# A change to a kernel

A Trainium2 kernel in raw Bass. Each change is traced through the code before it is run; then its result is given, and at the end why.

## The inputs

From the reference program:

~~~python
kernel_name = 'mk_adaln_d2_jaxref_r4_f7faf7'
~~~

The reference program's inputs, by name, type and shape:

~~~text
L0_attn_x: float32 [8, 512, 256]
L0_attn_Wqkv: float32 [768, 256]
L0_attn_Wproj: float32 [256, 256]
L0_attn_bproj: float32 [256]
L0_ffn_centroids: float32 [8, 256]
L0_ffn_ln_g: float32 [8, 256]
L0_ffn_ln_b: float32 [8, 256]
L0_ffn_w1: float32 [8, 1024, 256]
L0_ffn_b1: float32 [8, 1024]
L0_ffn_w2: float32 [8, 256, 1024]
L0_ffn_b2: float32 [8, 256]
L0_c: float32 [8, 256]
L0_wmod: float32 [256, 1536]
L1_attn_Wq: float32 [256, 256]
L1_attn_Wk: float32 [256, 256]
L1_attn_Wv: float32 [256, 256]
L1_attn_Wfc: float32 [256, 256]
L1_ffn_Wg: float32 [256, 8]
L1_ffn_W1: float32 [8, 256, 512]
L1_ffn_W2: float32 [8, 512, 256]
L1_c: float32 [8, 256]
L1_wmod: float32 [256, 1536]
~~~

## The kernel

This version passes the check below. Parts that the changes do not touch are left out, as marked.

~~~python
from contextlib import ExitStack
import numpy as np
import concourse.bass as bass
from concourse import mybir
ALU = mybir.AluOpType
ACT = mybir.ActivationFunctionType
AX = mybir.AxisListType
F32 = mybir.dt.float32
I32 = mybir.dt.int32
U32 = mybir.dt.uint32
P = 128
B, S, D = 8, 512, 256
T = B * S
NT = T // P
TB = S // P
C = D // P
H, HD = 16, 16
E = 8
F0, F1 = 1024, 512
NTILE = NT + E - 1
# ... lines 21 to 28 left out
    before = (p[:, None] < p[None, :])
# ... lines 30 to 39 left out
def two_layer_kernel(nc, a, dbg=None):
    ctx = ExitStack()
    with ctx:
        def sbuf(name, cols, dt=F32):
            return ctx.enter_context(nc.sbuf_tensor(name, [P, cols], dt))
        def sem(name):
            return ctx.enter_context(nc.semaphore(name))
        x = sbuf("x", NT * D)
        rows = sbuf("rows", NT * D)
        wlo = sbuf("wlo", 16384)
        whi = sbuf("whi", 16384)
# ... lines 51 to 53 left out
        slot_i = sbuf("slot_i", NT, I32)
        weight = sbuf("weight", NT)
# ... lines 56 to 60 left out
        small = sbuf("small", 96)
# ... lines 62 to 64 left out
        idx = [sbuf(f"idx{i}", 1, I32) for i in range(2)]
        psall = ctx.enter_context(nc.psum_tensor("psall", [P, 8 * 512], F32))
        ps = [psall[:, i * 512:(i + 1) * 512] for i in range(8)]
        x3 = x[:, :].rearrange("p (t d) -> p t d", d=D)
# ... lines 69 to 72 left out
        ident, before, ones, blocks = (cst[:, i * P:(i + 1) * P] for i in range(4))
# ... lines 74 to 85 left out
        slots_in = nc.dram_tensor("slots_in", [NTILE * P, D], F32).ap()
        slots_out = nc.dram_tensor("slots_out", [NTILE * P, D], F32).ap()
        s_x, s_cst, s_w1, s_w2, s_wa, s_modbc = (sem(n) for n in ("s_x", "s_cst", "s_w1", "s_w2", "s_wa", "s_modbc"))
        s_zero, s_scat, s_l1w, s_bias = (sem(n) for n in ("s_zero", "s_scat", "s_l1w", "s_bias"))
        class Chain:
            def __init__(self, eng, name):
                self.eng, self.sem, self.base, self.n, self.off = eng, sem(name), 0, 0, 0
            def put(self, ins):
                ins.then_inc(self.sem, 1)
                self.n += 1
                return ins
            def sync(self):
                self.eng.wait_ge(self.sem, self.off + (self.base + self.n))
            def do(self, ins):
                self.put(ins)
                self.sync()
            def loop(self, i, per):
                self.base, self.n, self.off, self.per = self.base + self.n, 0, i * per, per
            def end(self, times):
                assert self.n == self.per, f"marks in the body: {self.n}, not {self.per}"
                self.base, self.n, self.off = self.base + self.n * times, 0, 0
        def settle(eng):
            eng.nop(nofuse=True)
        def bc_mid(ap, n):
            return ap.unsqueeze(1).broadcast_to([ap.shape[0], n, ap.shape[1]])
        def bc_last(ap, n):
            return ap.unsqueeze(2).broadcast_to([ap.shape[0], ap.shape[1], n])
        cv = Carve(whi)
        wmod = cv(2 * C * 6 * D).rearrange("p (l c n) -> p l c n", l=2, c=C)
        cT = cv(2 * C * B)
        sgm = cv(2 * C * B)
# ... lines 117 to 123 stand in the diff
            @block.sync
            def _(eng):
                eng.dma_start(cT, a["cT"]).then_inc(s_c, 16)
# ... lines 127 to 139 stand in the diff
                eng.activation(sgm, cT, ACT.Exp, scale=-1.0).then_inc(s_e, 1)
            @block.vector
            def _(eng):
                ch = Chain(eng, "s_v0")
                eng.memset(zeros, 0.0).then_inc(s_z, 1)
# ... lines 145 to 147 left out
                ch.do(eng.tensor_scalar(sgm, sgm, 1.0, None, ALU.add))
                ch.do(eng.reciprocal(sgm, sgm))
                eng.tensor_tensor(cT, cT, sgm, ALU.mult).then_inc(s_sc, 1)
                eng.wait_ge(s_mm, 1)
                for n in range(6):
                    ch.put(eng.tensor_copy(mr[0:B, n * 512:(n + 1) * 512], ps[n][0:B, :]))
                ch.put(eng.tensor_copy(modT[:, :], ps[6][:, 0:2 * 12 * B]))
                ch.sync()
                for part in (CA, CB):
                    ch.put(eng.tensor_scalar(mr3[0:B, :, part, :], mr3[0:B, :, part, :], 1.0, None, ALU.add))
                    ch.put(eng.tensor_scalar(modT4[:, :, 2 * part:2 * part + 2, :],
                                             modT4[:, :, 2 * part:2 * part + 2, :], 1.0, None, ALU.add))
                ga3, gs3 = (g[0:B, :].rearrange("p (l d) -> p l d", l=2) for g in (g_abs, g_sgn))
# ... lines 161 to 166 left out
                eng.memset(small[:, 0:1], 0.0).then_inc(s_mr, 1)
            @block.tensor
            def _(eng):
                eng.wait_ge(s_sc, 1)
                c4 = cT.rearrange("p (l c b) -> p l c b", l=2, c=C)
                for l in range(2):
                    for n in range(3):
                        for c in range(C):
                            eng.matmul(ps[3 * l + n][0:B, :], c4[:, l, c, :], wmod[:, l, c, n * 512:(n + 1) * 512],
                                       start=c == 0, stop=c == C - 1)
                    for j in range(12):
                        for c in range(C):
                            last = eng.matmul(ps[6][:, (l * 12 + j) * B:(l * 12 + j + 1) * B],
                                              wmod[:, l, c, j * P:(j + 1) * P], c4[:, l, c, :],
                                              start=c == 0, stop=c == C - 1)
                last.then_inc(s_mm, 1)
        cv = Carve(whi)
# ... lines 184 to 206 left out
        def load_modbc(eng, parts):
            for n, (l, j) in enumerate(parts):
                eng.dma_start(modbc[:, :, n, :],
                              mod_rows4[:, l, j, :].unsqueeze(0).broadcast_to([P, B, D])).then_inc(s_modbc, 16)
        names = "mv1 rs1 n nT hT q eq phiq kv ek phik kvo kvm att o oT oTc pr pa mv2 rs2 h mv3 rs3 n2 hTT hTc aff key gh gx"
        ev = {n: sem("a_" + n) for n in names.split()}
        def run(eng, stages, ch=None, per=0):
            def step(s):
                for lag, stage in stages:
                    if not isinstance(s, int) or 0 <= s - lag < B:
                        stage(s - lag)
            step(0)
            step(1)
            with eng.Fori(2, B) as s:
                if ch:
                    ch.loop(s - 2, per)
                step(s)
                if ch:
                    ch.end(B - 2)
            step(B)
            step(B + 1)
        def wait_prev(eng, s, b, per=1):
            if not (isinstance(b, int) and b == 0):
                eng.wait_ge(s, b * per)
        with nc.Block() as block:
            @block.sync
            def _(eng):
                eng.dma_start(wqkv, a["wqkv0"]).then_inc(s_wa, 16)
                eng.dma_start(wproj, a["wproj0"]).then_inc(s_wa, 16)
# ... lines 236 to 241 stand in the diff
            def _(eng):
                ch = Chain(eng, "s_va")
                eng.wait_ge(s_x, 16)
                eng.wait_ge(s_cst, 16)
                def xk(b):
                    return [x3[:, bass.ds(b * TB + k, 1), :].rearrange("p o d -> p (o d)") for k in range(TB)]
                def mb(b, j):
                    return modbc[:, bass.ds(b, 1), j, :].broadcast_to([P, TB, D])
                def then(b, name, ins):
                    ins.then_inc(ev[name], 1)
                    eng.wait_ge(ev[name], b + 1)
                def moments(b, which, tiles):
                    st_, mv_, _ = stat_sets[which - 1]
                    settle(eng)
                    for k, ap in enumerate(tiles):
                        last = eng.bn_stats(st_[:, 6 * k:6 * k + 6], ap)
                    ch.do(last)
                    settle(eng)
                    for k in range(TB):
                        last = eng.bn_aggr(mv_[:, 2 * k:2 * k + 2], st_[:, 6 * k:6 * k + 6])
                    last.then_inc(ev[f"mv{which}"], 1)
                def normalize(b, which, outs, ins):
# ... lines 264 to 271 left out
                def norm_x(b):
                    wait_prev(eng, ev["nT"], b)
                    normalize(b, 1, [n3[:, k, :] for k in range(TB)], xk(b)).then_inc(ev["n"], 1)
# ... lines 275 to 280 left out
                def phi_k(b, tiles):
                    for k in tiles:
                        eng.wait_ge(ev["ek"], b * TB + (k + 1))
                        ch.do(eng.tensor_scalar(fk3[:, k, :], fk3[:, k, :], 1.0, None, ALU.min))
                        eng.scalar_tensor_tensor(fk3[:, k, :], ps[k % 2][:, 0:D], 0.0, fk3[:, k, :], ALU.max, ALU.add).then_inc(ev["phik"], 1)
                def mask_kv(b):
                    eng.wait_ge(ev["kvo"], b + 1)
                    wait_prev(eng, ev["att"], b)
                    for c in range(C):
                        eng.tensor_tensor(kvm[c][:, 0:P], ps[2 + c][:, 0:P], blocks, ALU.mult)
                        last = eng.tensor_scalar(kvm[c][:, P:PW], head_of, ps[2 + c][:, P:P + 1], None, ALU.mult)
                    last.then_inc(ev["kvm"], 1)
                def divide(b):
# ... lines 294 to 296 left out
                    out = fk.rearrange("p (k c h d) -> p c k h d", k=TB, c=C, d=HD)
                    for c in range(C):
                        last = eng.tensor_scalar(dens[:, c], att[:, c, :, P:PW], ATT_EPS, None, ALU.add)
                    ch.do(last)
                    ch.do(eng.reciprocal(den_sb, den_sb))
                    for c in range(C):
                        last = eng.tensor_tensor(out[:, c], att[:, c, :, 0:P].rearrange("p k (h d) -> p k h d", d=HD),
                                                 dens[:, c].unsqueeze(3).broadcast_to([P, TB, PH, HD]), ALU.mult)
# ... lines 305 to 310 stand in the diff
                    ch.do(eng.tensor_tensor(h3, h3, mb(b, 0), ALU.mult))
                    xb = x3[:, bass.ds(b * TB, TB), :]
                    ch.do(eng.tensor_tensor(xb, xb, h3, ALU.add))
                def stats_sum(b):
                    moments(b, 2, xk(b))
                def norm_h(b):
                    _, mv_, rs_ = stat_sets[1]
                    c1, s1 = (modbc[:, bass.ds(b, 1), j, :].rearrange("p o d -> p (o d)") for j in (1, 2))
                    eng.wait_ge(ev["rs2"], b + 1)
                    for k, xt in enumerate(xk(b)):
                        last = eng.scalar_tensor_tensor(h3[:, k, :], xt, mv_[:, 2 * k:2 * k + 1], c1, ALU.subtract, ALU.mult)
                    ch.do(last)
                    for k in range(TB):
                        last = eng.scalar_tensor_tensor(h3[:, k, :], h3[:, k, :], rs_[:, k:k + 1], s1, ALU.mult, ALU.add)
                    then(b, "h", last)
                    moments(b, 3, [h3[:, k, :] for k in range(TB)])
                def norm_rows(b):
                    normalize(b, 3, [rows3[:, bass.ds(b * TB + k, 1), :].rearrange("p o d -> p (o d)") for k in range(TB)],
                              [h3[:, k, :] for k in range(TB)]).then_inc(ev["n2"], 1)
                def keep_scores(b):
# ... lines 331 to 338 stand in the diff
            @block.gpsimd
            def _(eng):
                eng.wait_ge(s_modbc, 64)
                def add_h(b):
                    eng.wait_ge(ev["n2"], b + 1)
                    eng.wait_ge(ev["hTT"], b + 1)
                    eng.tensor_tensor(h3, h3, modbc[:, bass.ds(b, 1), 3, :].broadcast_to([P, TB, D]), ALU.mult).then_inc(ev["gh"], 1)
                    eng.wait_ge(ev["gh"], b + 1)
                    xb = x3[:, bass.ds(b * TB, TB), :]
                    eng.tensor_tensor(xb, xb, h3, ALU.add).then_inc(ev["gx"], 1)
                run(eng, [(2, add_h)])
            @block.scalar
            def _(eng):
                eng.preload_act_table_set("natural_log_exp_and_others")
                s_ln = [sem(f"a_ln{i}") for i in range(3)]
                def rstd_of(which):
                    _, mv_, rs_ = stat_sets[which - 1]
                    def stage(b):
                        eng.wait_ge(ev[f"mv{which}"], b + 1)
                        var = mv_.rearrange("p (k s) -> p k s", s=2)[:, :, 1]
                        eng.activation(rs_, var, ACT.Ln, bias=eps_t[:, :]).then_inc(s_ln[which - 1], 1)
                        eng.wait_ge(s_ln[which - 1], b + 1)
                        eng.activation(rs_, rs_, ACT.Exp, scale=-0.5).then_inc(ev[f"rs{which}"], 1)
# ... lines 362 to 376 left out
                def keep_kv(tiles):
                    def stage(b):
                        for k in tiles:
                            eng.wait_ge(ev["kv"], b * TB + (k + 1))
                            if k == 0:
                                wait_prev(eng, ev["kvo"], b)
                                wait_prev(eng, ev["oT"], b)
                            eng.activation(vs4[:, k, :, 0:P], ps[k % 2][:, D:2 * D].rearrange("p (c n) -> p c n", c=C), ACT.Copy)
                            eng.activation(fk3[:, k, :], ps[k % 2][:, 0:D], ACT.Exp).then_inc(ev["ek"], 1)
# ... lines 386 to 400 left out
            def _(eng):
                eng.wait_ge(s_cst, 16)
                eng.wait_ge(s_wa, 64)
# ... lines 404 to 412 left out
                def turn(src, at, ready, done, freed):
                    def stage(b):
                        eng.wait_ge(ev[ready], b + 1)
                        freed(b)
                        for k in range(TB):
                            for c in range(C):
                                last = eng.transpose(ps[at + c][:, k * P:(k + 1) * P], src[:, k, c * P:(c + 1) * P], ident)
                        last.then_inc(ev[done], 1)
# ... lines 421 to 461 left out
        cv = Carve(whi)
        onehot, eqx, rank, tt, incl, tmp = (cv(NT * E) for _ in range(6))
        gtx, thr_b, sel = (cv(NT * E) for _ in range(3))
        mx, amin, anyt = cv(NT), cv(NT), cv(NT)
# ... lines 466 to 482 left out
        def choose(eng, ch):
# ... lines 484 to 486 left out
            ch.do(eng.tensor_reduce(amin, te(eqx), AX.X, ALU.min))
            return eng.tensor_tensor(te(onehot), bc_mid(iota_e, NT), bc_last(amin, E), ALU.is_equal)
        def place(eng, ch):
            prefix_dve(eng, ch)
            total = incl.rearrange("p (e t) -> p e t", e=E)[:, :, NT - 1]
            ch.do(eng.tensor_scalar(cnt_i, total, float(P - 1), None, ALU.add))
            ch.do(eng.tensor_scalar(cnt_i, cnt_i, 7, None, ALU.arith_shift_right))
            ch.do(eng.tensor_copy(tiles_f, cnt_i))
            ch.do(eng.tensor_tensor_scan(tiles_incl, ones[:, 0:E], tiles_f, 0.0, ALU.mult, ALU.add))
            ch.do(eng.tensor_tensor(tiles_f, tiles_incl, tiles_f, ALU.subtract))
            ch.do(eng.tensor_scalar(tiles_f, tiles_f, float(P), None, ALU.mult))
            ch.do(eng.tensor_tensor(te(rank), te(rank), bc_mid(tiles_f, NT), ALU.add))
            ch.do(eng.tensor_tensor(rank, rank, onehot, ALU.mult))
            ch.do(eng.tensor_reduce(amin, te(rank), AX.X, ALU.add))
            ch.put(eng.tensor_copy(slot_i[:, :], amin))
            ch.do(eng.tensor_tensor(te(cmp), bc_last(tile_no, E), bc_mid(tiles_incl, NTILE + 1), ALU.is_ge))
            ch.do(eng.tensor_reduce(texp_f, te(cmp), AX.X, ALU.add))
            ch.put(eng.tensor_scalar(tile_expert[:, :], texp_f, float(E - 1), None, ALU.min))
            ch.sync()
        def scatter_rows(eng, first):
            for t in range(NT):
                eng.indirect_dma_start(slots_in, bass.IndirectOffsetOnAxis(slot_i[:, t:t + 1].bitcast(U32), 0), rows3[:, t, :], None,
# ... lines 509 to 515 stand in the diff
                choose(eng, ch).then_inc(p_one, 1)
                eng.wait_ge(p_pre, 1)
                place(eng, ch)
                eng.memset(small[:, 0:1], 0.0).then_inc(p_plan, 1)
                eng.wait_ge(p_exp, 1)
                ch.do(eng.tensor_scalar(weight[:, :], weight[:, :], 1.0, None, ALU.add))
                ch.do(eng.reciprocal(weight[:, :], weight[:, :]))
            @block.scalar
            def _(eng):
                eng.wait_ge(p_one, 1)
                eng.activation(weight[:, :], mx, ACT.Exp, scale=-1.0).then_inc(p_exp, 1)
            @block.tensor
            def _(eng):
                eng.wait_ge(p_one, 1)
                prefix_pe(eng, onehot).then_inc(p_pre, 1)
            @block.gpsimd
            def _(eng):
                eng.wait_ge(p_plan, 1)
                scatter_rows(eng, 0)
        class Tile:
            def __init__(self, i, at):
                self.j, self.par, self.pairs = i * 2 + at, at % 2, i + at // 2
# ... lines 538 to 540 left out
        def pipeline(eng, stages, head, count=NTILE):
# ... lines 542 to 553 left out
        def expert_stage(tag, cv, w_up, w_down, nf, prep_in, hidden_act, finish, waits):
# ... lines 555 to 560 left out
            e_ = {n: sem(f"{tag}_{n}") for n in "tin inT up hid tr act dn out".split()}
            s_in = [sem(f"{tag}_in{i}") for i in range(2)]
            s_st = [sem(f"{tag}_st{i}") for i in range(2)]
# ... lines 564 to 566 left out
            head = 6
            def expert_of(eng, t):
                return eng.value_load(tile_expert[0:1, bass.ds(t.j, 1)], min_val=0, max_val=E - 1)
            with nc.Block() as block:
                @block.sync
                def _(eng):
                    waits(eng, "sync")
                    def load(t):
                        if t.after(2):
                            eng.wait_ge(e_["tin"], t.j - 1)
                        eng.dma_start(xin[t.par], in_d[bass.ds(t.j, 1)].rearrange("o p d -> p (o d)")).then_inc(s_in[t.par], 16)
                    pipeline(eng, [(0, load)], head)
                @block.gpsimd
                def _(eng):
                    def store(t):
                        eng.wait_ge(e_["out"], t.j + 1)
                        eng.dma_start(out_d[bass.ds(t.j, 1)].rearrange("o p d -> p (o d)"), fout[t.par]).then_inc(s_st[t.par], 16)
                    pipeline(eng, [(3, store)], head)
                    for par in range(2):
                        eng.wait_ge(s_st[par], 16 * ((NTILE + 1 - par) // 2))
# ... lines 587 to 626 left out
                def _(eng):
                    waits(eng, "scalar")
                    def act_in(t):
                        e = expert_of(eng, t)
                        eng.wait_ge(e_["tin"], t.j + 1)
                        if t.after(2):
                            eng.wait_ge(e_["up"], t.j - 1)
                        settle(eng)
                        prep_in(eng, e, inT[t.par], b_in).then_inc(e_["inT"], 1)
                    def act_hidden(t):
                        e = expert_of(eng, t)
                        eng.wait_ge(e_["tr"], t.j + 1)
                        if t.after(2):
                            eng.wait_ge(e_["dn"], t.j - 1)
                        settle(eng)
                        hidden_act(eng, e, hidT[t.par], b_tr).then_inc(e_["act"], 1)
                    pipeline(eng, [(0, act_in), (2, act_hidden)], head)
                @block.vector
                def _(eng):
                    waits(eng, "vector")
                    def copy_hidden(t):
                        eng.wait_ge(e_["up"], t.j + 1)
                        if t.after(2):
                            eng.wait_ge(e_["tr"], t.j - 1)
                        for n in range(nbank):
                            last = eng.tensor_copy(hid[t.par][:, n * 512:(n + 1) * 512], b_up[n][:, :])
                        last.then_inc(e_["hid"], 1)
                    def out_rows(t):
                        e = expert_of(eng, t)
                        eng.wait_ge(e_["dn"], t.j + 1)
                        if t.after(2):
                            eng.wait_ge(s_st[t.par], t.pairs * 16)
                        finish(eng, e, fout[t.par], b_dn[t.par]).then_inc(e_["out"], 1)
                    pipeline(eng, [(1, copy_hidden), (3, out_rows)], head)
        cv = Carve(rows)
        g0T = cv(C * E).rearrange("p (c e) -> p c e", c=C)
        be0T = cv(C * E).rearrange("p (c e) -> p c e", c=C)
        b1T = cv(F0 // P * E).rearrange("p (f e) -> p f e", e=E)
# ... lines 665 to 671 stand in the diff
                eng.dma_start(b2bc, a["b2"].unsqueeze(0).broadcast_to([P, E, D])).then_inc(s_bias, 16)
            else:
# ... lines 674 to 680 stand in the diff
                                      scale=g0T[:, c, bass.ds(e, 1)], bias=be0T[:, c, bass.ds(e, 1)])
            return last
        def relu0(eng, e, dst, banks):
            for f in range(F0 // P):
                last = eng.activation(dst[:, f * P:(f + 1) * P], banks[f // 4][:, (f % 4) * P:(f % 4 + 1) * P], ACT.Relu,
                                      bias=b1T[:, f, bass.ds(e, 1)])
            return last
        def finish0(eng, e, dst, bank):
            return eng.tensor_tensor(dst, bank[:, 0:D], b2bc[:, bass.ds(e, 1), :].rearrange("p o d -> p (o d)"), ALU.add)
        expert_stage("f0", cv, wlo[:, :].rearrange("p (e c n) -> p e c n", e=E, c=C),
                     whi[:, :].rearrange("p (e f n) -> p e f n", e=E, n=D), F0 // P, prep0, relu0, finish0, waits0)
        GR = P // 8
        cv = Carve(whi)
        modbc = cv(B * 4 * D).rearrange("p (b j d) -> p b j d", b=B, d=D)
# ... lines 695 to 701 left out
        cw = Carve(wlo)
        qk16 = [cw(4 * 8 * P).rearrange("p (n t) -> p n t", n=4 * 8) for _ in range(2)]
        qg = [cw(H * P).rearrange("p (t h) -> p t h", t=P) for _ in range(2)]
        h1s, h1T, tmp1, tmp2 = cw(D), cw(D), cw(D), cw(D)
        vp = [cw(GR * (HD + 1)).rearrange("p (g n) -> p g n", g=GR) for _ in range(2)]
        sc = [cw(GR * 32).rearrange("p (g n) -> p g n", n=32) for _ in range(2)]
        fin = [vs[:, 0:D], vs[:, D:2 * D]]
        vrow, orow = vs[:, 2 * D:3 * D], vs[:, 3 * D:4 * D]
        oc = extra[:, 0:D].rearrange("p (g d) -> p g d", g=GR)
        ln1, ln2 = ([(small[:, o:o + 6], small[:, o + 6:o + 8], small[:, o + 8:o + 9]) for o in at] for at in ((0, 9), (18, 27)))
        mx1, rs1 = small[:, 64:80], small[:, 80:96]
        b_s = psall[:, 0:4 * 512].rearrange("p (g n) -> p g n", g=GR)
        b_qk, b_turn, b_o, b_v = ps[4], ps[5], ps[6], ps[7]
        b_pv = b_o[:, 0:GR * (HD + 1)].rearrange("p (g n) -> p g n", g=GR)
# ... lines 716 to 718 left out
        v_d = nc.dram_tensor("v_turn", [NT, P, D], F32).ap()
        o_d = [nc.dram_tensor(f"o_turn{i}", [P, D], F32).ap() for i in range(2)]
        class Token:
            def __init__(self, i, at):
                self.t, self.par, self.pairs, self.b = i * 4 + at, at % 2, i * 2 + at // 2, i + at // 4
                self.static = isinstance(i, int)
            def after(self, n):
                return not self.static or self.t >= n
            def wait(self, eng, s, ahead):
# ... lines 728 to 747 stand in the diff
        s_gat = [sem(f"s_gat{i}") for i in range(2)]
        s_qst, s_qld, s_vld, s_ost, s_old = (sem(n) for n in ("s_qst", "s_qld", "s_vld", "s_ost", "s_old"))
        s_vone, s_ebz = sem("s_vone"), sem("s_ebz")
        with nc.Block() as block:
            @block.sync
            def _(eng):
                eng.dma_start(wqkv1, a["wqkv1"]).then_inc(s_wa, 16)
                eng.dma_start(wfc, a["wfc"]).then_inc(s_wa, 16)
                eng.dma_start(wg, a["wg"]).then_inc(s_wa, 16)
                eng.dma_start(mask, a["mask"]).then_inc(s_wa, 16)
                load_modbc(eng, [(0, GB), (1, GA), (1, CB), (1, SB_)])
                def store_qkv(t):
                    eng.wait_ge(c_["qke"], t.t + 1)
                    eng.dma_start(qk_d[t.par].rearrange("(c p) t -> p c t", p=P), qkT.rearrange("p (c t) -> p c t", c=4)).then_inc(s_qst, 16)
                    settle(eng)
                    eng.dma_start(v_d[bass.ds(t.t, 1)].rearrange("o p d -> (o p) d"), vrow).then_inc(s_qst, 16)
                def load_qk(t):
                    eng.wait_ge(s_qst, t.t * 32 + 32)
                    settle(eng)
                    t.wait(eng, c_["ss"], -2)
                    eng.dma_start(qk16[t.par][0:HD], qk_d[t.par].rearrange("(n d) t -> d n t", d=HD)).then_inc(s_qld, 16)
# ... lines 769 to 776 left out
                def store_o(t):
                    eng.wait_ge(c_["oc"], t.t + 1)
                    eng.dma_start(o_d[t.par].rearrange("(g t) (h d) -> (t h) g d", g=GR, d=HD), oc).then_inc(s_ost, 16)
# ... lines 780 to 784 left out
                token_pipeline(eng, [(8, store_o), (8, load_o), (6, load_v), (2, store_qkv), (2, load_qk)])
            @block.gpsimd
            def _(eng):
                eng.memset(vp[0][:, :, HD:HD + 1], 1.0)
                eng.memset(vp[1][:, :, HD:HD + 1], 1.0).then_inc(s_vone, 1)
                eng.memset(ebd[0], 0.0)
                eng.memset(ebd[1], 0.0).then_inc(s_ebz, 1)
                eng.wait_ge(s_wa, 128)
                def gather(t):
                    if t.after(2):
                        eng.wait_ge(c_["f"], t.t - 1)
                    eng.tensor_copy(idx[t.par][:, :], slot_i[:, bass.ds(t.t, 1)]).then_inc(c_["gi"], 1)
                    eng.wait_ge(c_["gi"], t.t + 1)
                    settle(eng)
                    eng.indirect_dma_start(fin[t.par], None, slots_out, bass.IndirectOffsetOnAxis(idx[t.par][:, :].bitcast(U32), 0),
                                           bounds_check=NTILE * P - 1, oob_is_err=False).then_inc(s_gat[t.par], 16)
                def mask_scores(t):
                    eng.wait_ge(c_["comp"], t.t + 1)
                    s3 = sc[t.par]
                    eng.tensor_tensor(s3, s3, bc_mid(mask, GR), ALU.add).then_inc(c_["msk"], 1)
# ... lines 805 to 837 stand in the diff
                        eng.wait_ge(c_["nT"], t.t)
                    eng.tensor_scalar(n1, xt(t), ln1[t.par][1][:, 0:1], ln1[t.par][2], ALU.subtract, ALU.mult).then_inc(c_["n"], 1)
                def norm2(t):
                    eng.wait_ge(c_["rs2"], t.t + 1)
# ... lines 842 to 849 stand in the diff
                    settle(eng)
                    eng.tensor_copy(key3[:, bass.ds(t.t, 1), :].rearrange("p o e -> p (o e)"), b_lg).then_inc(c_["key"], 1)
# ... lines 852 to 858 stand in the diff
                    if t.after(2):
                        eng.wait_ge(c_["pv"], t.t - 1)
                    else:
                        eng.wait_ge(s_ebz, 1)
                    for q in range(4):
                        rows_q = slice(32 * q, 32 * q + 32)
                        last = eng.transpose(ebd[t.par][rows_q, :, 32 * q:32 * q + 32], sc[t.par][rows_q])
                    last.then_inc(c_["et"], 1)
                def divide(t):
# ... lines 868 to 877 stand in the diff
                eng.preload_act_table_set("natural_log_exp_and_others")
                def rstd_of(t, n, ln, mv_name, done):
                    eng.wait_ge(c_[mv_name], t.t + 1)
                    eng.activation(ln[2], ln[1][:, 1:2], ACT.Ln, bias=eps_t[:, :]).then_inc(s_l[n], 1)
                    eng.wait_ge(s_l[n], t.t + 1)
                    eng.activation(ln[2], ln[2], ACT.Exp, scale=-0.5).then_inc(c_[done], 1)
                def rstd1(t):
                    rstd_of(t, 0, ln1[t.par], "mv1", "rs1")
                def rstd2(t):
                    rstd_of(t, 1, ln2[t.par], "mv2", "rs2")
                def shift_h(t):
# ... lines 889 to 891 left out
                    settle(eng)
                    for c in range(C):
                        last = eng.activation(hTk[:, c * P:(c + 1) * P], b_turn[:, c * P:(c + 1) * P], ACT.Identity,
                                              scale=modT4[:, 1, 2 * CA + c, bass.ds(t.b, 1)], bias=modT4[:, 1, 2 * SA + c, bass.ds(t.b, 1)])
# ... lines 896 to 908 left out
                def order_q(t):
                    eng.wait_ge(s_qld, t.t * 16 + 16)
                    t.wait(eng, c_["ss"], -2)
                    eng.activation(qg[t.par][0:HD], qk16[t.par][0:HD, 0:H, :].rearrange("p h t -> p t h"), ACT.Copy).then_inc(c_["qo"], 1)
# ... lines 913 to 918 left out
                def keep_h(t):
                    eng.wait_ge(c_["h"], t.t + 1)
                    settle(eng)
                    eng.activation(rows3[:, bass.ds(t.t, 1), :].rearrange("p o d -> p (o d)"), h1s, ACT.Copy).then_inc(c_["h1r"], 1)
# ... lines 923 to 926 left out
                def exps(t):
                    eng.wait_ge(c_["sub"], t.t + 1)
                    eng.activation(sc[t.par], sc[t.par], ACT.Exp, scale=HD ** -0.5).then_inc(c_["ex"], 1)
# ... lines 930 to 932 left out
            def _(eng):
                eng.wait_ge(s_wa, 128)
# ... lines 935 to 996 left out
        q_sub, q_exp, q_part, q_cnt, q_gt, q_ng, q_eq, q_pe, q_one, q_pre, q_plan = (
            sem("q_" + n) for n in "sub exp part cnt gt ng eq pe one pre plan".split())
        thr_f, cand_f = thr.bitcast(F32), cand.bitcast(F32)
        with nc.Block() as block:
            @block.sync
            def _(eng):
                eng.dma_start(wlo[:, 0:8192], a["W1"]).then_inc(s_l1w, 16)
                eng.dma_start(wlo[:, 8192:16384], a["W2"]).then_inc(s_l1w, 16)
            @block.vector
            def _(eng):
                ch = Chain(eng, "s_vq")
                ch.do(eng.tensor_reduce(mx, key3, AX.X, ALU.max))
                eng.tensor_tensor(key3, key3, bc_last(mx, E), ALU.subtract).then_inc(q_sub, 1)
# ... lines 1010 to 1016 left out
                with eng.Fori(0, PROB_BITS) as i:
# ... lines 1018 to 1020 left out
                    eng.tensor_reduce(part, te(tmp).rearrange("p t e -> p e t"), AX.X, ALU.add).then_inc(q_part, 1)
# ... lines 1022 to 1028 left out
                eng.tensor_reduce(part, te(gtx).rearrange("p t e -> p e t"), AX.X, ALU.add).then_inc(q_gt, 1)
                eng.tensor_tensor(te(sel), key3, bc_mid(thr_f, NT), ALU.is_equal).then_inc(q_eq, 1)
# ... lines 1031 to 1048 left out
                eng.memset(small[:, 0:1], 0.0).then_inc(q_plan, 1)
            @block.scalar
            def _(eng):
                eng.wait_ge(q_sub, 1)
                eng.activation(key[:, :], key[:, :], ACT.Exp).then_inc(q_exp, 1)
            @block.tensor
            def _(eng):
                with eng.Fori(0, PROB_BITS) as i:
                    eng.wait_ge(q_part, i + 1)
                    eng.matmul(ps[0][:, 0:E], ones, part, start=True, stop=True).then_inc(q_cnt, 1)
                eng.wait_ge(q_gt, 1)
                eng.matmul(ps[2][:, 0:E], ones, part, start=True, stop=True)
                eng.wait_ge(q_eq, 1)
                prefix_pe(eng, sel).then_inc(q_pe, 1)
                eng.wait_ge(q_one, 1)
                prefix_pe(eng, onehot).then_inc(q_pre, 1)
            @block.gpsimd
            def _(eng):
                eng.wait_ge(q_plan, 1)
                scatter_rows(eng, NT)
# ... lines 1069 to 1072 left out
            return eng.activation(dst, bank[:, 0:D], ACT.Copy)
        def gelu1(eng, e, dst, banks):
            return eng.activation(dst, banks[0][:, :], ACT.Gelu)
        def finish1(eng, e, dst, bank):
            return eng.tensor_copy(dst, bank[:, 0:D])
        expert_stage("f1", Carve(rows), wlo[:, 0:8192].rearrange("p (e c n) -> p e c n", e=E, c=C),
# ... lines 1079 to 1122 stand in the diff
    import concourse.bacc as bacc
    from concourse.bass_utils import run_bass_kernel_spmd
    def k_major(w):
        w = np.asarray(w)
        w = w.reshape(*w.shape[:-2], w.shape[-2] // P, P, w.shape[-1])
        return np.ascontiguousarray(np.moveaxis(w, -2, 0))
    def turned(w):
        return np.swapaxes(np.asarray(w), -1, -2)
    arrays = {
# ... lines 1132 to 1138 left out
        "w1": k_major(turned(L0_ffn_w1)).reshape(P, -1),
        "b1T": k_major(turned(L0_ffn_b1)),
        "w2": k_major(turned(L0_ffn_w2)).reshape(P, -1),
        "b2": np.asarray(L0_ffn_b2),
# ... lines 1143 to 1162 left out
~~~

## The check

Each version is built for the chip and then run in the instruction-level simulator with its race detector on. The run must end, and the outputs must be finite and agree with the reference within bounds. A version can fail by a data race, a semaphore race, a deadlock, NaN or inf, wrong values, a read of memory that it has not written, or a refusal by the build. The simulator fills memory that was never written with NaN and refuses most reads of bytes that still belong to an earlier tile.

## Change 1, to the kernel above

~~~diff
--- before.py
+++ after.py
@@ -117,7 +117,7 @@
         mr = cv(2 * 6 * D)
         g_abs = cv(2 * D)
         g_sgn = cv(2 * D)
-        zeros = cv(D)
+        zeros = wlo[:, 0:D]
         mr3 = mr.rearrange("p (l j d) -> p l j d", l=2, d=D)
         s_c, s_e, s_sc, s_mm, s_mr, s_md, s_z = (sem(n) for n in ("s_c", "s_e", "s_sc", "s_mm", "s_mr", "s_md", "s_z"))
         with nc.Block() as block:
@@ -127,13 +127,9 @@
                 eng.dma_start(wmod, a["wmod"]).then_inc(s_c, 16)
                 eng.dma_start(cst[:, :], a["consts"]).then_inc(s_cst, 16)
                 eng.dma_start(x3, a["x"].rearrange("(t p) d -> p t d", p=P)).then_inc(s_x, 16)
-                eng.wait_ge(s_z, 1)
-                eng.dma_start(slots_in.rearrange("(j p) d -> p j d", p=P), bc_mid(zeros, NTILE)).then_inc(s_zero, 16)
-                eng.dma_start(wlo[:, :], a["w1"]).then_inc(s_w1, 16)
                 eng.wait_ge(s_mr, 1)
                 eng.dma_start(mod_d, mr[0:B, :]).then_inc(s_md, 16)
                 eng.wait_ge(s_md, 16)
-                eng.wait_ge(s_zero, 16)
             @block.scalar
             def _(eng):
                 eng.wait_ge(s_c, 32)
@@ -236,6 +232,10 @@
                 eng.dma_start(cent, a["cent"]).then_inc(s_wa, 16)
                 eng.dma_start(bproj, a["bproj"].partition_broadcast(P)).then_inc(s_wa, 16)
                 load_modbc(eng, [(0, GA), (0, CB), (0, SB_), (0, GB)])
+                eng.wait_ge(s_z, 1)
+                eng.dma_start(slots_in.rearrange("(j p) d -> p j d", p=P), bc_mid(zeros, NTILE)).then_inc(s_zero, 16)
+                eng.wait_ge(s_zero, 16)
+                eng.dma_start(wlo[:, :], a["w1"]).then_inc(s_w1, 16)
                 eng.wait_ge(s_wa, 64)
                 eng.wait_ge(s_modbc, 64)
             @block.vector
@@ -305,6 +305,8 @@
                     last.then_inc(ev["o"], 1)
                 def add_attention(b):
                     eng.wait_ge(ev["pr"], b + 1)
+                    eng.wait_ge(s_wa, 64)
+                    eng.wait_ge(s_modbc, 64)
                     wait_prev(eng, ev["gx"], b)
                     wait_prev(eng, ev["hTT"], b)
                     then(b, "pa", eng.tensor_tensor(h3, b_pr.rearrange("p (k d) -> p k d", d=D), bc_mid(bproj, TB), ALU.add))
@@ -331,8 +333,6 @@
                     eng.wait_ge(ev["aff"], b + 1)
                     settle(eng)
                     eng.tensor_copy(key3[:, bass.ds(b * TB, TB), :].rearrange("p k e -> p (k e)"), ps[4][:, 0:TB * E]).then_inc(ev["key"], 1)
-                eng.wait_ge(s_wa, 64)
-                eng.wait_ge(s_modbc, 64)
                 run(eng, [(2, divide), (1, phi_q), (2, add_attention), (1, lambda b: phi_k(b, (0, 1))), (2, stats_sum),
                           (1, lambda b: phi_k(b, (2, 3))), (0, stats_x), (2, norm_h), (1, mask_kv), (0, norm_x),
                           (2, norm_rows), (2, keep_scores)], ch, 13)
@@ -509,7 +509,14 @@
                                        bounds_check=NTILE * P - 1, oob_is_err=False).then_inc(s_scat, 16)
             eng.wait_ge(s_scat, 16 * (first + NT))
         p_one, p_pre, p_mx, p_exp, p_plan = (sem(n) for n in ("p_one", "p_pre", "p_mx", "p_exp", "p_plan"))
+        plan_cols = 4096
+        assert cv.at <= plan_cols
         with nc.Block() as block:
+            @block.sync
+            def _(eng):
+                eng.dma_start(whi[:, plan_cols:], a["w2"][:, plan_cols:]).then_inc(s_w2, 16)
+                eng.wait_ge(p_plan, 1)
+                eng.dma_start(whi[:, 0:plan_cols], a["w2"][:, 0:plan_cols]).then_inc(s_w2, 16)
             @block.vector
             def _(eng):
                 ch = Chain(eng, "s_vp")
@@ -665,7 +672,6 @@
         b2bc = cv(E * D).rearrange("p (e d) -> p e d", e=E)
         def waits0(eng, who):
             if who == "sync":
-                eng.dma_start(whi[:, :], a["w2"]).then_inc(s_w2, 16)
                 eng.dma_start(g0T, a["ln_gT"]).then_inc(s_bias, 16)
                 eng.dma_start(be0T, a["ln_bT"]).then_inc(s_bias, 16)
                 eng.dma_start(b1T, a["b1T"]).then_inc(s_bias, 16)
@@ -674,7 +680,7 @@
                 eng.wait_ge(s_bias, 64)
                 if who == "tensor":
                     eng.wait_ge(s_w1, 16)
-                    eng.wait_ge(s_w2, 16)
+                    eng.wait_ge(s_w2, 32)
         def prep0(eng, e, dst, bank):
             for c in range(C):
                 last = eng.activation(dst[:, c * P:(c + 1) * P], bank[:, c * P:(c + 1) * P], ACT.Identity,
@@ -728,20 +734,22 @@
                 if self.after(-ahead):
                     count = self.t + (ahead + 1)
                     eng.wait_ge(s, min(count, NT) if self.static else count)
-        def token_pipeline(eng, stages):
+        def token_pipeline(eng, stages, ch=None, per=0):
             head = 12
             def step(i, at):
-                for lags, stage in stages:
-                    tokens = [Token(i, at - lag) if not isinstance(i, int) or 0 <= at - lag < NT else None for lag in lags]
-                    if any(tokens):
-                        stage(*tokens)
-            stages = [(lags if isinstance(lags, tuple) else (lags,), stage) for lags, stage in stages]
+                for lag, stage in stages:
+                    if not isinstance(i, int) or 0 <= at - lag < NT:
+                        stage(Token(i, at - lag))
             for at in range(head):
                 step(0, at)
             with eng.Fori(0, (NT - head) // 4) as i:
+                if ch:
+                    ch.loop(i, 4 * per)
                 for k in range(4):
                     step(i, head + k)
-            for at in range(NT, NT + max(max(lags) for lags, _ in stages)):
+                if ch:
+                    ch.end((NT - head) // 4)
+            for at in range(NT, NT + max(lag for lag, _ in stages)):
                 step(0, at)
         names = "f mv1 rs1 n nT hT qkv qke qo ss comp msk sub ex et pv oc tO oT pr pa mv2 rs2 h h1r tH h1T lg key gi"
         c_ = {n: sem("c_" + n) for n in names.split()}
@@ -805,33 +813,29 @@
                 token_pipeline(eng, [(5, mask_scores), (0, gather)])
             @block.vector
             def _(eng):
-                ch = {}
+                ch = Chain(eng, "s_vc")
                 eng.wait_ge(s_modbc, 128)
-                s_d = {n: sem("cd_" + n) for n in "t1 x1 b1 t2 x2 b2 n2a n2b mx rc".split()}
-                def then(t, name, ins):
-                    ins.then_inc(s_d[name], 1)
-                    eng.wait_ge(s_d[name], t.t + 1)
                 def xt(t):
                     return x3[:, bass.ds(t.t, 1), :].rearrange("p o d -> p (o d)")
                 def mb(t, j):
                     return modbc[:, bass.ds(t.b, 1), j, :].rearrange("p o d -> p (o d)")
-                def moments(t, ln, names, done):
-                    settle(eng)
-                    then(t, names, eng.bn_stats(ln[0], xt(t)))
+                def moments(t, ln, done):
+                    settle(eng)
+                    ch.do(eng.bn_stats(ln[0], xt(t)))
                     settle(eng)
                     eng.bn_aggr(ln[1], ln[0]).then_inc(c_[done], 1)
                 def add_experts(t):
                     eng.wait_ge(s_gat[t.par], t.pairs * 16 + 16)
-                    then(t, "t1", eng.scalar_tensor_tensor(tmp1, fin[t.par], weight[:, bass.ds(t.t, 1)], mb(t, 0), ALU.mult, ALU.mult))
+                    ch.do(eng.scalar_tensor_tensor(tmp1, fin[t.par], weight[:, bass.ds(t.t, 1)], mb(t, 0), ALU.mult, ALU.mult))
                     eng.tensor_tensor(xt(t), xt(t), tmp1, ALU.add).then_inc(c_["f"], 1)
                     eng.wait_ge(c_["f"], t.t + 1)
-                    moments(t, ln1[t.par], "b1", "mv1")
+                    moments(t, ln1[t.par], "mv1")
                 def add_attention(t):
                     eng.wait_ge(c_["pr"], t.t + 1)
                     eng.tensor_tensor(tmp2, b_pr, mb(t, 1), ALU.mult).then_inc(c_["pa"], 1)
                     eng.wait_ge(c_["pa"], t.t + 1)
-                    then(t, "x2", eng.tensor_tensor(xt(t), xt(t), tmp2, ALU.add))
-                    moments(t, ln2[t.par], "b2", "mv2")
+                    ch.do(eng.tensor_tensor(xt(t), xt(t), tmp2, ALU.add))
+                    moments(t, ln2[t.par], "mv2")
                 def norm1(t):
                     eng.wait_ge(c_["rs1"], t.t + 1)
                     if t.after(1):
@@ -842,8 +846,8 @@
                     if t.after(1):
                         eng.wait_ge(c_["h1r"], t.t)
                         eng.wait_ge(c_["tH"], t.t)
-                    then(t, "n2a", eng.tensor_scalar(h1s, xt(t), ln2[t.par][1][:, 0:1], ln2[t.par][2], ALU.subtract, ALU.mult))
-                    then(t, "n2b", eng.tensor_tensor(h1s, h1s, mb(t, 2), ALU.mult))
+                    ch.do(eng.tensor_scalar(h1s, xt(t), ln2[t.par][1][:, 0:1], ln2[t.par][2], ALU.subtract, ALU.mult))
+                    ch.do(eng.tensor_tensor(h1s, h1s, mb(t, 2), ALU.mult))
                     eng.tensor_tensor(h1s, h1s, mb(t, 3), ALU.add).then_inc(c_["h"], 1)
                 def keep_logits(t):
                     eng.wait_ge(c_["lg"], t.t + 1)
@@ -852,7 +856,7 @@
                 def sub_max(t):
                     s3 = sc[t.par]
                     eng.wait_ge(c_["msk"], t.t + 1)
-                    then(t, "mx", eng.tensor_reduce(mx1, s3, AX.X, ALU.max))
+                    ch.do(eng.tensor_reduce(mx1, s3, AX.X, ALU.max))
                     eng.tensor_tensor(s3, s3, bc_last(mx1, 32), ALU.subtract).then_inc(c_["sub"], 1)
                 def turn_exp(t):
                     eng.wait_ge(c_["ex"], t.t + 1)
@@ -868,10 +872,10 @@
                     eng.wait_ge(c_["pv"], t.t + 1)
                     if t.after(1):
                         eng.wait_ge(s_ost, t.t * 16)
-                    then(t, "rc", eng.reciprocal(rs1, b_pv[:, :, HD]))
+                    ch.do(eng.reciprocal(rs1, b_pv[:, :, HD]))
                     eng.tensor_tensor(oc, b_pv[:, :, 0:HD], bc_last(rs1, HD), ALU.mult).then_inc(c_["oc"], 1)
                 token_pipeline(eng, [(2, norm1), (11, norm2), (8, divide), (10, add_attention), (6, turn_exp),
-                                     (11, keep_logits), (5, sub_max), (1, add_experts)])
+                                     (11, keep_logits), (5, sub_max), (1, add_experts)], ch, 8)
             @block.scalar
             def _(eng):
                 s_l = [sem("ca_l1"), sem("ca_l2")]
@@ -1079,44 +1083,46 @@
                      wlo[:, 8192:16384].rearrange("p (e f n) -> p e f n", e=E, n=D), F1 // P, prep1, gelu1, finish1, waits1)
         cv = Carve(whi)
         gb1 = cv(B * D).rearrange("p (b d) -> p b d", b=B)
-        fr = [cv(D) for _ in range(TB)]
+        NG = 2 * TB
+        fr = [cv(D) for _ in range(NG)]
+        idx_f = cv(NG, I32)
         z_gb, z_gi, z_f, z_out = (sem("z_" + n) for n in "gb gi f out".split())
-        z_gat = [sem(f"z_gat{k}") for k in range(TB)]
+        z_gat = [sem(f"z_gat{k}") for k in range(NG)]
         with nc.Block() as block:
             @block.sync
             def _(eng):
                 eng.dma_start(gb1, mod_rows4[:, 1, GB, :].unsqueeze(0).broadcast_to([P, B, D])).then_inc(z_gb, 16)
                 out_b = a["out"].rearrange("(b k p) d -> b p k d", k=TB, p=P)
                 with eng.Fori(0, B) as b:
-                    eng.wait_ge(z_f, b * TB + (TB + 1))
+                    eng.wait_ge(z_f, b * TB + (TB + NG))
                     eng.dma_start(out_b[bass.ds(b, 1)].rearrange("o p k d -> p (o k) d"), x3[:, bass.ds(b * TB, TB), :]).then_inc(z_out, 16)
                 eng.wait_ge(z_out, 16 * B)
             @block.gpsimd
             def _(eng):
-                with eng.Fori(0, B) as b:
-                    for k in range(TB):
-                        eng.wait_ge(z_f, b * TB + 1)
-                        eng.tensor_copy(idx[k % 2][:, :], slot_i[:, bass.ds(b * TB + k, 1)]).then_inc(z_gi, 1)
-                        eng.wait_ge(z_gi, b * TB + (k + 1))
+                with eng.Fori(0, NT // NG) as i:
+                    for k in range(NG):
+                        eng.wait_ge(z_f, i * NG + (k + 1))
+                        eng.tensor_copy(idx_f[:, k:k + 1], slot_i[:, bass.ds(i * NG + k, 1)]).then_inc(z_gi, 1)
+                        eng.wait_ge(z_gi, i * NG + (k + 1))
                         settle(eng)
-                        eng.indirect_dma_start(fr[k], None, slots_out, bass.IndirectOffsetOnAxis(idx[k % 2][:, :].bitcast(U32), 0),
+                        eng.indirect_dma_start(fr[k], None, slots_out, bass.IndirectOffsetOnAxis(idx_f[:, k:k + 1].bitcast(U32), 0),
                                                bounds_check=NTILE * P - 1, oob_is_err=False).then_inc(z_gat[k], 16)
-                        if k >= 1:
-                            eng.wait_ge(z_gat[k - 1], b * 16 + 16)
             @block.vector
             def _(eng):
                 ch = Chain(eng, "s_vz")
-                eng.memset(small[:, 0:1], 0.0).then_inc(z_f, 1)
+                eng.memset(small[:, 0:1], 0.0).then_inc(z_f, NG)
                 eng.wait_ge(z_gb, 16)
-                with eng.Fori(0, B) as b:
-                    ch.loop(b, TB)
-                    for k in range(TB):
-                        xk = x3[:, bass.ds(b * TB + k, 1), :].rearrange("p o d -> p (o d)")
-                        eng.wait_ge(z_gat[k], b * 16 + 16)
-                        ch.do(eng.scalar_tensor_tensor(fr[k], fr[k], weight[:, bass.ds(b * TB + k, 1)],
-                                                       gb1[:, bass.ds(b, 1), :].rearrange("p o d -> p (o d)"), ALU.mult, ALU.mult))
+                with eng.Fori(0, NT // NG) as i:
+                    ch.loop(i, NG)
+                    for k in range(NG):
+                        t = i * NG + k
+                        xk = x3[:, bass.ds(t, 1), :].rearrange("p o d -> p (o d)")
+                        eng.wait_ge(z_gat[k], i * 16 + 16)
+                        ch.do(eng.scalar_tensor_tensor(fr[k], fr[k], weight[:, bass.ds(t, 1)],
+                                                       gb1[:, bass.ds(i * (NG // TB) + k // TB, 1), :].rearrange("p o d -> p (o d)"),
+                                                       ALU.mult, ALU.mult))
                         eng.tensor_tensor(xk, xk, fr[k], ALU.add).then_inc(z_f, 1)
-                    ch.end(B)
+                    ch.end(NT // NG)
 def kernel(L0_attn_x, L0_attn_Wqkv, L0_attn_Wproj, L0_attn_bproj, L0_ffn_centroids, L0_ffn_ln_g, L0_ffn_ln_b,
            L0_ffn_w1, L0_ffn_b1, L0_ffn_w2, L0_ffn_b2, L0_c, L0_wmod, L1_attn_Wq, L1_attn_Wk, L1_attn_Wv,
            L1_attn_Wfc, L1_ffn_Wg, L1_ffn_W1, L1_ffn_W2, L1_c, L1_wmod):
~~~

### Trace

1. The diff, hunk by hunk.
- `zeros` moves from the `whi` carve to `wlo[:, 0:D]`.
- The sync queue of the first block loses the zero fill of `slots_in`, the `w1` load and `wait_ge(s_zero, 16)`. All three go to sync in the attention block (`s_z`, `s_zero`, `s_w1`).
- The vector waits `s_wa` 64 and `s_modbc` 64 move from the block head into `add_attention`.
- The planning block gains a sync queue that loads `w2` into `whi[:, 4096:]` at once, and into `whi[:, 0:4096]` after `p_plan` (`s_w2`, total 32). `waits0` drops its load and waits 32.
- `token_pipeline` takes single lags and an optional Chain. Vector drops the `cd_` semaphores for Chain `s_vc`, 8 per token.
- The final block goes to `NG = 8` row buffers, `idx_f`, 8 gather semaphores and 4 trips.

2. Zero fill. The writer is `eng.memset(zeros, 0.0).then_inc(s_z, 1)`, now into `wlo` columns 0..255. The reader is the DMA to `slots_in` after `wait_ge(s_z, 1)`. Does the `w1` load overwrite `zeros` while that DMA reads? Sync waits `s_zero` 16 between the two, and the Trainium skill states that the full 16 means that all data landed. The earlier code left `w1` in `wlo` from the first block on, so attention keeps nothing there. The scatter into `slots_in` comes one block later, after sync passed `s_zero`. Closed.

3. Moved vector waits. Which vector stages read `bproj` or `modbc`? `add_attention` reads `bproj` and `mb(b, 0)`, and `norm_h` reads slots 1 and 2. In the stage list `add_attention` (lag 2) stands before `norm_h` (lag 2). `mask_kv` reads `blocks`, a view of `cst`, guarded by `s_cst`; `head_of` is defined in lines left out. Both waits ask for the full totals, four DMAs of 16 each. No Chain mark is added, so 13 stays.

4. Planning block, upper part. `cv = Carve(whi)` holds nine areas of NT*E = 256 columns, which is 2304, then `mx, amin, anyt` of 32 each, then areas in lines left out. `assert cv.at <= plan_cols` bounds them all by 4096. `whi[:, 4096:]` is therefore disjoint from the planning data.

5. Planning block, lower part. The DMA writes columns 0..4095 after `wait_ge(p_plan, 1)`, so every access to the carve must be ordered before `p_plan`.
- Vector: `choose` increments `p_one`; the queue waits `p_pre`; `place` ends with `ch.sync()`; then the memset of `small` increments `p_plan`. Later vector work touches only `weight`, an sbuf tensor of its own.
- Tensor: `prefix_pe(eng, onehot)` increments `p_pre`, which vector waited for. Ordered.
- Gpsimd: `scatter_rows` reads `slot_i` and `rows3`, outside `whi`.
- Scalar: `wait_ge(p_one, 1)`, then `eng.activation(weight[:, :], mx, ACT.Exp, scale=-1.0).then_inc(p_exp, 1)`. It reads `mx`, which is `cv(NT)` in `whi`, below column 4096 by the assert.

6. Is the scalar read ordered before the DMA? Its only completion signal is `p_exp`. The sole wait on it is vector's `wait_ge(p_exp, 1)`, which stands after the memset that raises `p_plan`. Sync waits `p_plan` only. The values are: `p_one` = 1 releases scalar and tensor; tensor gives `p_pre` = 1; vector runs `place` and gives `p_plan` = 1; sync issues the write. At no point on that chain need `p_exp` be 1. A late scalar engine would read `w2` values as `mx`. `p_mx` is created but no printed line of this block uses it. The body of `prefix_dve` is left out, but the wait on `p_exp` is printed in the block after `place`. The Trainium skill says the engines have their own instruction streams and synchronise only through semaphores. Scalar's likely head start is timing, not an order. Before the change the `w2` load sat in the next block, behind the block's end. This is a read/write race on the bytes of `mx`.

7. `s_w2`: two loads of 16, tensor waits 32, the full total. Closed.

8. Chain in the token block. Marks per token: `add_experts` 2 (product, `bn_stats`), `add_attention` 2, `norm2` 2, `sub_max` 1, `divide` 1, total 8. The loop body has 4 tokens, 32 marks, and `self.per` is 32. There are (32-12)/4 = 5 trips, so `end` adds 160. On the middle trip i = 2, `off` is 64 and the first wait is base + 65, which equals the marks issued. The epilogue continues from there. The printed stage lists use integer lags; some lists are left out.

9. Final block. `z_f` starts at 8. Gpsimd at i=0, k=0..7 waits 1..8, all met. At i=1, k=0 it waits 9, met once the add on `fr[0]` is done. At i=3, k=7 it waits 32, available after 24 adds. Vector waits `z_gat[k]` at i*16+16, one DMA in flight per semaphore. `idx_f[k]` is rewritten only after that gather was waited for. Sync at b=0 waits 12 (8 + 4 adds), and at b=7 waits 40 (8 + 32). The `gb1` index is i*2 + k//4, correct at t = 8i+k. Space is 2048 + 2048 + 8 columns of 16384.

10. Is `then_inc(z_f, NG)` on a memset legal? The Trainium skill lists compute semaphores as stepping by 1. Whether the builder enforces that is not shown, so a refusal stays a small chance.

11. Weighing. The unordered pair of step 6, the scalar read of `mx` against the DMA into `whi[:, 0:4096]`, is present on every schedule as a missing order, and it is met in the planning block before the token and final blocks. Wrong values would need scalar to lag far behind, which is unlikely. The forecast is a report from the race detector.

Verdict before the run: it fails with a data race (chance of passing: 7 in 100).

### Result

The version failed with a data race.

~~~text
RaceCondition: Single-core race (core 0)
WRITE(whi) without proper synchronization with prior op READ(whi) which is Activation instruction #178, but this WRITE is only synchronized with Activation instructions through #177. The current op is SDMA packets on HWDGE queue of SP (qSPDynamicHW) engines 0,1,2,3,4,5,6,7,8,9,10,11,12,13,14,15 (#16 on engine 0).
Prior Instruction I-1228 : ACT Activation wait:S[p_one]>=1 out=[dt.float32@weight_set:[[32, 128], [1, 32]]] in=[dt.float32@whi_set+2304:[[16384, 128], [1, 32]], 0, -1, 0] func=ActivationFunctionType.Exp  update:S[p_exp]++1
Current Instruction I-1173 :  SP DMACopy wait:S[p_plan]>=1 out=[dt.float32@whi_set:[[16384, 128], [1, 4096]]] in=[dt.float32@in_w2_set:[[16384, 128], [1, 4096]]] queue=qSPDynamicHW mode=Copy oob_is_err=True cce_op=AluOpType.bypass single_packet=False ant_dge_precooked=True  update:S[s_w2]+=16
~~~

## Trying a fix

Step 6 found this fault: the READ is Activation I-1228 on `mx` at `whi_set+2304`, which raises `p_exp`; the WRITE is SP's I-1173 over 4096 columns, waiting only for `p_plan`. The repair makes sync wait for `p_exp`, leaving vector's order alone.

~~~diff
--- before.py
+++ after.py
@@ -517,4 +517,5 @@
                 eng.dma_start(whi[:, plan_cols:], a["w2"][:, plan_cols:]).then_inc(s_w2, 16)
                 eng.wait_ge(p_plan, 1)
+                eng.wait_ge(p_exp, 1)
                 eng.dma_start(whi[:, 0:plan_cols], a["w2"][:, 0:plan_cols]).then_inc(s_w2, 16)
             @block.vector
~~~

`p_exp` rises when the activation completes, so its read of `mx` now precedes the lower load. The activation needs only `p_one`, so the new wait closes no cycle; `p_exp` rises once and both waits ask for 1. `s_w2` still totals 32. The remaining risk is a second fault in the token or final block that this race hid; the counts of steps 8 and 9 make that less likely than a pass. Chance of passing: 84 in 100.

The patched version passed the check.

The pass confirms that `p_exp` was the missing order and that no second fault stood behind the race in the simulator; the patched version was not run on a chip. The patch cures the fault and keeps every part of the change. It gives up only the lower load's freedom to start before the activation completes. Vector's wait on `p_exp` could instead move ahead of the memset that raises `p_plan`, but that would hold gpsimd's scatter too.

## Why change 1 failed

The deciding rule is that engines run in parallel and synchronise only through semaphores. Before the change the load stood in `waits0`, in the following block, behind the end of the planning block.

A chip is exposed too: a late activation would read `w2` values and spoil `weight`. This was not run on a chip.

The trace in hindsight. The forecast was right. Step 6 decided it by listing what `p_plan` implies and finding `p_exp` absent. Steps 8 and 9 hold on recount: 8 marks per token and 32 per trip, 5 trips give 160, and `z_f` ends at 8 + 32 = 40, which meets the last sync wait of 40.

Step 10's doubt about `then_inc(z_f, NG)` is settled for build and simulator, because the patched version keeps it and passed; the chip is not settled. Steps 3, 4, 5, 6 and 8 touch left-out lines: `head_of`, the rest of the carve, the body of `prefix_dve`, and some stage lists. The assert covers the carve's size, and the pass agrees with the rest.

To carry over. When a load into reused memory moves from after a block into that block, list every engine that still reads or writes those bytes and check that the load's wait implies that each of these accesses has completed. Here that took `p_exp` besides `p_plan`.
